# A change to a kernel

A Trainium2 kernel in raw Bass. Each change is traced through the code before it is run; then its result is given, and at the end why.

## The inputs

The reference program's inputs, by name, type and shape:

~~~text
L0_attn_x: float32 [1, 1024, 256]
L0_attn_wq: float32 [256, 2048]
L0_attn_w_down: float32 [256, 128]
L0_attn_w_up: float32 [128, 4096]
L0_attn_wo: float32 [2048, 256]
L0_ffn_router_w: float32 [64, 256]
L0_ffn_w1: float32 [64, 96, 256]
L0_ffn_v1: float32 [64, 96, 256]
L0_ffn_w2: float32 [64, 96, 256]
L0_c: float32 [1, 256]
L0_wmod: float32 [256, 1536]
L1_attn_ln_gamma: float32 [256]
L1_attn_ln_beta: float32 [256]
L1_attn_expand: float32 [1088, 256]
L1_attn_project: float32 [256, 512]
L1_attn_pos_mult: float32 []
L1_ffn_gate_w: float32 [8, 256]
L1_ffn_expert_wg: float32 [8, 352, 256]
L1_ffn_expert_wd: float32 [8, 256, 176]
L1_ffn_shared_wg: float32 [704, 256]
L1_ffn_shared_wd: float32 [256, 352]
L1_c: float32 [1, 256]
L1_wmod: float32 [256, 1536]
~~~

## The kernel

This version passes the check below. Parts that the changes do not touch are left out, as marked.

~~~python
from contextlib import ExitStack
import concourse.bass as bass
from concourse import mybir
F32 = mybir.dt.float32
F32R = mybir.dt.float32r
BF16 = mybir.dt.bfloat16
ALU = mybir.AluOpType
ACT = mybir.ActivationFunctionType
AX = mybir.AxisListType.X
P = 128
T = 1024
NT = T // P
D = 256
KD = D // P
# ... lines 15 to 25 left out
QK1, EXP1 = D // 8, 2 * D
# ... lines 27 to 31 left out
def wait_pos(eng, sem, count):
    if not isinstance(count, int) or count > 0:
        eng.wait_ge(sem, count)
# ... lines 35 to 42 left out
def modulation(nc, src, cst, late, modv, s_col, x_res, load_sem, norm_sems, stats, mv):
    with ExitStack() as ctx:
# ... lines 45 to 49 left out
        ps = [ctx.enter_context(nc.psum_tensor(f"mod_ps{i}", [P, 512], F32)) for i in range(3)]
# ... lines 51 to 53 left out
        with nc.Block() as block:
# ... lines 55 to 68 left out
            def _(act):
                act.wait_ge(c_loaded, 32)
                act.activation(s_col[:], c_col[:], ACT.Silu).then_inc(silu_done, 1)
            @block.tensor
            def _(pe):
                pe.wait_ge(wmod_loaded, 16)
                pe.wait_ge(wide_done, KD)
                for n in range(3):
                    for k in range(KD):
                        mm = pe.matmul(ps[n][:], s_wide[:, k, :], wmod[:, k, n * 512:(n + 1) * 512], start=(k == 0), stop=(k == KD - 1))
                    mm.then_inc(mod_ready, 1)
            @block.vector
            def _(dve):
# ... lines 82 to 87 left out
                for n in range(3):
                    dve.wait_ge(mod_ready, n + 1)
                    dve.tensor_copy(modv[0][:, n * 512:(n + 1) * 512], ps[n][:]).then_inc(mod_copied, 1)
                dve.wait_ge(mod_copied, 3)
                finish_modulation(dve, modv[0][:].rearrange("p (a b d) -> p a b d", a=2, b=3), gneg, gsign, gate_step)
class NormSems:
# ... lines 94 to 150 stand in the diff
        rstd = ctx.enter_context(nc.sbuf_tensor(f"{tag}_rstd", [P, NT], F32))
        h = ctx.enter_context(nc.sbuf_tensor(f"{tag}_h", [P, NT, D], F32))
        cols = ctx.enter_context(nc.sbuf_tensor(f"{tag}_cols", [P, 2, KD], F32))
        ps = [[ctx.enter_context(nc.psum_tensor(f"{tag}_ps{k}{i}", [P, 512], F32)) for i in range(2)] for k in range(KD)]
        col_ps = ctx.enter_context(nc.psum_tensor(f"{tag}_col_ps", [P, 2, KD, P], F32))
        norms, turns, folded = sems.norms, sems.turns, sems.folded
        with nc.Block() as block:
            @block.sync
            def _(sp):
                if loads is not None:
                    loads(sp)
            @block.scalar
            def _(act):
                act.activation(std[:], mv[:, :, 1], ACT.Sqrt, bias=eps_col[:]).then_inc(sems.std, 1)
                act.wait_ge(sems.cols, 2 * folded + 2)
                for t in range(NT):
                    act.wait_ge(sems.turned, turns + t + 1)
                    act.activation(hT[:, 0, t * P:(t + 1) * P], ps[0][t % 2][:, 0:P], ACT.Identity, scale=cols[:, 0, 0:1],
                                   bias=cols[:, 1, 0:1]).then_inc(sems.copied, 1)
            @block.tensor
            def _(pe):
                for j, row in enumerate((scale, shift)):
                    for k in range(KD):
# ... lines 174 to 180 stand in the diff
                    for k in range(KD):
                        mm = pe.transpose(ps[k][t % 2][:, 0:P], h[:, t, k * P:(k + 1) * P], ident[:])
                    mm.then_inc(sems.turned, 1)
            @block.vector
            def _(dve):
                def fold(t):
                    dve.wait_ge(sems.turned, turns + t + 1)
                    dve.tensor_scalar(hT[:, 1, t * P:(t + 1) * P], ps[1][t % 2][:, 0:P], cols[:, 0, 1:2], cols[:, 1, 1:2],
                                      ALU.mult, ALU.add).then_inc(sems.copied_k1, 1)
# ... lines 190 to 204 left out
def latent(nc, hT, ckvT, ckv, w_down, ident):
    with ExitStack() as ctx:
        ps = [ctx.enter_context(nc.psum_tensor(f"lat_ps{i}", [P, 512], F32)) for i in range(4)]
        lat_ready, lat_copied, turned, ckv_copied = (nc.alloc_semaphore("lat_" + n) for n in ("ready", "copied", "turned", "ckv_copied"))
# ... lines 209 to 221 left out
            def _(dve):
                for c in range(2):
                    dve.wait_ge(lat_ready, c + 1)
                    dve.tensor_copy(ckvT[:, c * 512:(c + 1) * 512], ps[c][:]).then_inc(lat_copied, 1)
            @block.scalar
            def _(act):
                for c in range(2):
                    act.wait_ge(turned, c + 1)
                    act.activation(ckv[:, 4 * c:4 * c + 4, :], ps[2 + c][:].rearrange("p (n l) -> p n l", n=4), ACT.Copy).then_inc(ckv_copied, 1)
def attention0(nc, src, hT, ckvT, ckv, outT, wv_t, wo, late_loaded, rope, rope_loaded, ident, mask_w, wide):
    with ExitStack() as ctx:
        def sb(name, shape, dt=F32):
            return ctx.enter_context(nc.sbuf_tensor(name, shape, dt))
# ... lines 235 to 237 left out
        w_hi = [sb(f"w_hi{b}", [P, KD + 1, DH], F32R) for b in range(2)]
        w_lo = [sb(f"w_lo{b}", [P, KD + 1, DH], F32R) for b in range(2)]
        hT_hi, hT_lo = sb("hT_hi", [P, KD, T], F32R), sb("hT_lo", [P, KD, T], F32R)
        ckvT_hi, ckvT_lo = sb("ckvT_hi", [P, T], F32R), sb("ckvT_lo", [P, T], F32R)
        qk_hi = [sb(f"qk_hi{b}", [P, 2, T], F32R) for b in range(2)]
# ... lines 243 to 251 left out
        sems = []
        def sem(n):
            sems.append(nc.alloc_semaphore("a0_" + n))
            return sems[-1]
# ... lines 256 to 302 left out
        def half(j):
            return slice(j // 2 * 512, (j // 2 + 1) * 512)
        with nc.Block() as block:
            @block.sync
            def _(sp):
                def load(h):
                    wait_pos(sp, w_split, h)
                    sp.dma_start(w_qk[:, 0:KD, :], wq_d[:, :, bass.ds(h * DH, DH)]).then_inc(w_ready, 16)
                    sp.dma_start(w_qk[:, KD, :], wk_d[:, bass.ds(h * DH, DH)]).then_inc(w_ready, 16)
                load(0)
                with sp.Fori(1, H) as h:
                    load(h)
# ... lines 315 to 512 left out
    def __init__(self, sb, tok_T, table, wide, w_down):
        self.hT, self.h = tok_T, table[:].rearrange("p a (n d) -> p (a n) d", d=D)
        self.wmod = wide[:, 0:KD * 6 * D].rearrange("p (k n) -> p k n", k=KD)
        self.rw, self.tok_id = w_down[:, 0, :].rearrange("p (k e) -> p k e", k=KD), sb("tok_id", [P, NT, 2], BF16)
        self.ones_b, self.before_b = sb("ones_b", [P, P], BF16), sb("before_b", [P, P], BF16)
def output0(nc, src, done_sems, norm_sems, stats, mv, outT, wo, gate, x_res, scale, shift, routing, ident, eps_col):
    with ExitStack() as ctx:
        wo_hi, wo_lo = (ctx.enter_context(nc.sbuf_tensor(f"wo_{n}", [P, H, D], F32R)) for n in ("hi", "lo"))
        o_hi, o_lo = ([ctx.enter_context(nc.sbuf_tensor(f"o_{n}{i}", [P, H, P], F32R)) for i in range(2)] for n in ("hi", "lo"))
        part = [ctx.enter_context(nc.sbuf_tensor(f"wo_part{i}", [P, D], F32)) for i in range(2)]
        z = [ctx.enter_context(nc.sbuf_tensor(f"wo_z{i}", [P, D], F32)) for i in range(2)]
        std, rstd = (ctx.enter_context(nc.sbuf_tensor(f"wo_{n}", [P, NT], F32)) for n in ("std", "rstd"))
        ps = [ctx.enter_context(nc.psum_tensor(f"wo_ps{i}", [P, 512], F32)) for i in range(2)]
        turn_ps = [ctx.enter_context(nc.psum_tensor(f"wo_turn_ps{i}", [P, 512], F32)) for i in range(4)]
        y_ready, gated, added, hi_done, lo_done, std_done, rstd_done, z_done = (
            nc.alloc_semaphore("wo_" + n) for n in ("ready", "gated", "added", "hi_done", "lo_done", "std_done", "rstd_done", "z_done"))
        loaded, h_stored = nc.alloc_semaphore("r0_loaded"), nc.alloc_semaphore("r0_h_stored")
        routing.loaded, routing.h_stored = loaded, h_stored
        routing.h_rows = nc.dram_tensor("h1_rows", (T, D), F32).ap()
        norms, turns, h, hT = norm_sems.norms, norm_sems.turns, routing.h, routing.hT
# ... lines 533 to 544 left out
            def _(pool):
                nc.clear_and_free_semaphores(done_sems)
# ... lines 547 to 620 left out
        def sb(name, shape, dt=F32):
            return ctx.enter_context(nc.sbuf_tensor(name, shape, dt))
        def sem(n):
            return nc.alloc_semaphore("r0_" + n)
        rw, ones_b, before_b, tok_id, wmod = routing.rw, routing.ones_b, routing.before_b, routing.tok_id, routing.wmod
        hT, loaded, h_stored = routing.hT, routing.loaded, routing.h_stored
# ... lines 627 to 629 left out
        shifted, ex, marked = sb("r_shifted", [P, NT, E0]), sb("r_ex", [P, NT, E0]), sb("r_marked", [P, NT, E0])
# ... lines 631 to 634 left out
        ps = [ctx.enter_context(nc.psum_tensor(f"r_ps{i}", [P, 512], F32)) for i in range(4)]
# ... lines 636 to 647 left out
            def _(sp):
                load.constants(sp)
                for b in range(load.RING):
                    load(sp, b, b)
                sp.wait_ge(h_stored, 16 * NT)
# ... lines 653 to 689 left out
            def _(pool):
                pool.memset(posT[:], 0.0).then_inc(zeroed, 1)
                pool.wait_ge(loaded, 16 * 5)
                pool.tensor_copy(info[:, :, :, 3 * EPB:INFO], tok_id[:].unsqueeze(2).to_broadcast([P, NT, NSB, 2])).then_inc(zeroed, 1)
# ... lines 694 to 726 left out
class ExpertLoads0:
    RING = 4
    def __init__(self, nc, ctx, src, ident):
        def sb(name, shape, dt=F32):
            return ctx.enter_context(nc.sbuf_tensor(name, shape, dt))
        self.src, self.ident = src, ident
# ... lines 733 to 735 left out
        self.slot_c, self.own = sb("slot_c", [P, C0]), sb("e_own", [P, 3 * EPB])
        self.w_ready = [nc.alloc_semaphore(f"e0_w_ready{i}") for i in range(self.RING)]
        self.const_ready, self.y_ready = nc.alloc_semaphore("e0_const_ready"), nc.alloc_semaphore("e0_y_ready")
    def constants(self, sp):
        for dst, name in ((self.sel, "sel_b"), (self.c_col, "c_col"), (self.slot_c, "slot_c"), (self.own, "own_w")):
            sp.dma_start(dst[:], self.src[name]).then_inc(self.const_ready, 16)
    def __call__(self, sp, b, i):
# ... lines 743 to 749 stand in the diff
        def sem(n):
            return nc.alloc_semaphore("e0_" + n)
        w_up, w_dn, sel, c_col = load.w_up, load.w_dn, load.sel, load.c_col
# ... lines 753 to 764 left out
        part = sb("e_part", [P, NT // 2, 2, D])
        gneg, gsign = sb("gneg1", [P, 2, D]), sb("gsign1", [P, 2, D])
        up_ps = ctx.enter_context(nc.psum_tensor("e_up_ps", [P, 512], F32))
        turn_ps = ctx.enter_context(nc.psum_tensor("e_turn_ps", [P, 512], F32))
# ... lines 769 to 780 left out
        def turns(b):
            return real(b - 1) or real(b + 1) or real(b + AHEAD)
        STEPS = range(-AHEAD, NSB + 3)
        with nc.Block() as block:
            @block.sync
# ... lines 786 to 791 stand in the diff
                    wait_pos(pe, back_done, 2 * b + half)
                    pe.matmul(sel_ps[:], sel[:, b, :], posT[:, half * 512:(half + 1) * 512],
                              start=True, stop=True).then_inc(sel_ready, 1)
# ... lines 795 to 841 left out
            def _(act):
                for b in STEPS:
# ... lines 844 to 860 left out
                        ins.then_inc(turn_copied, 1)
                    if real(b - 2):
                        act.wait_ge(y_ready, b - 1)
# ... lines 864 to 869 stand in the diff
                    dve.wait_ge(sel_ready, 2 * b + half + 1)
                    wait_pos(dve, comb_done, b - 3)
                    dve.tensor_scalar(back[b % 4][:, half * 512:(half + 1) * 512], sel_ps[:], c_col[:], None, ALU.is_equal).then_inc(back_done, 1)
                def build_onehot(m):
                    wait_pos(dve, turned, m - 3)
# ... lines 875 to 908 left out
                for q in range(NT // 2):
                    dve.wait_ge(added, q + 1)
                    for t in (2 * q, 2 * q + 1):
                        tile_stats(dve, norm_sems, norm_sems.norms, x_res[:, t, :], stats, mv, t)
            @block.gpsimd
            def _(pool):
                for m in range(NSB):
                    pool.wait_ge(number_done, m + 1)
# ... lines 917 to 1034 stand in the diff
            return ctx.enter_context(nc.sbuf_tensor(name, shape, dt))
        def sem(n):
            return nc.alloc_semaphore("a1_" + n)
# ... lines 1038 to 1042 left out
        part = [sb(f"part1_{i}", [P, 2, D]) for i in range(2)]
# ... lines 1044 to 1047 left out
        w_loaded, s_ready, biased, max_done, exp_done, recip_done, norm_done, pv_done, o_copied, y_ready, y_step, added = (
            sem(n) for n in ("w_loaded", "s_ready", "biased", "max_done", "exp_done", "recip_done", "norm_done", "pv_done",
                             "o_copied", "y_ready", "y_step", "added"))
# ... lines 1051 to 1059 left out
            def _(sp):
                sp.dma_start(proj[:], src["project_t"]).then_inc(w_loaded, 16)
                for b in range(2):
                    weights.load(sp, b, b)
# ... lines 1064 to 1160 left out
        def sb(name, shape, dt=F32):
            return ctx.enter_context(nc.sbuf_tensor(name, shape, dt))
# ... lines 1163 to 1165 left out
        shifted, prob, above, equal, rank, ok, wts = (sb(f"r1_{n}", [P, NT, E1]) for n in
                                                      ("shifted", "prob", "above", "equal", "rank", "ok", "wts"))
        top = sb("r1_top", [P, NT, 8])
        ps = ctx.enter_context(nc.psum_tensor("r1_ps", [P, 512], F32))
        turn_ps = [ctx.enter_context(nc.psum_tensor(f"r1_turn_ps{i}", [P, 512], F32)) for i in range(2)]
# ... lines 1171 to 1199 left out
            def _(pool):
                pool.memset(combT_hi[:].bitcast(F32), 0.0).then_inc(comb_zeroed, 1)
                pool.memset(combT_lo[:].bitcast(F32), 0.0).then_inc(comb_zeroed, 1)
                pool.wait_ge(split_done, 1)
                pool.tensor_tensor(h_lo[:], hT[:], h_hi[:], ALU.subtract).then_inc(split_done, 1)
# ... lines 1205 to 1244 left out
        def sb(name, shape, dt=F32):
            return [ctx.enter_context(nc.sbuf_tensor(f"{name}{i}", shape, dt)) for i in range(2)]
        self.src = src
# ... lines 1248 to 1252 left out
    def load(self, sp, c, b):
        wait_pos(sp, self.up_split, c - 1)
        sp.dma_start(self.wu[b][:], self.src["w_up1"][:, bass.ds(c, 1)].rearrange("p a i -> p (a i)")).then_inc(self.ready[b], 16)
        wait_pos(sp, self.dn_split, c - 1)
        sp.dma_start(self.wd[b][:], self.src["w_dn1"][:, bass.ds(c, 1)].rearrange("p a d -> p (a d)")).then_inc(self.ready[b], 16)
# ... lines 1258 to 1261 left out
def experts1(nc, weights, h_hi, h_lo, combT_hi, combT_lo, gate, x_res, out):
    with ExitStack() as ctx:
        def sb(name, shape, dt=F32):
            return ctx.enter_context(nc.sbuf_tensor(name, shape, dt))
        def sem(n):
            return nc.alloc_semaphore("e1_" + n)
# ... lines 1268 to 1271 left out
        a_hi, a_lo = ([sb(f"a_{n}{i}", [P, T], F32R) for i in range(2)] for n in ("hi", "lo"))
        part = sb("e1_part", [P, NT // 2, 2, D])
        ring = [ctx.enter_context(nc.psum_tensor(f"up1_ps{i}", [P, W], F32)) for i in range(4)]
        sum_ps = ctx.enter_context(nc.psum_tensor("e1_sum_ps", [P, NT // 2, 2, D], F32))
        dn_hi, gate_ready, lin_ready, wt_ready, sil_done, glu_done, act_done, hi_done, lo_done, dn_done, gated, added = (
            sem(n) for n in ("dn_hi", "gate_ready", "lin_ready", "wt_ready", "sil_done", "glu_done", "act_done", "hi_done",
                             "lo_done", "dn_done", "gated", "added"))
# ... lines 1279 to 1290 left out
        with nc.Block() as block:
# ... lines 1292 to 1323 left out
                def product(out, b, g, toks):
                    for k in range(KD):
                        cols = slice((2 * k + g) * P, (2 * k + g + 1) * P)
                        for n, (w, h) in enumerate(((wu_hi, h_hi), (wu_lo, h_hi), (wu_hi, h_lo))):
                            mm = pe.matmul(out[:], w[b][:, cols], h[:, k, toks], start=(k == 0 and n == 0), stop=(k == KD - 1 and n == 2))
                    return mm
# ... lines 1330 to 1371 left out
            def _(dve):
# ... lines 1373 to 1393 left out
                for q in range(NT // 2):
                    dve.tensor_tensor(part[:, q], sum_ps[:, q], gate.unsqueeze(1).to_broadcast([P, 2, D]), ALU.mult).then_inc(gated, 1)
                dve.wait_ge(gated, NT // 2)
# ... lines 1397 to 1403 stand in the diff
        posT = sb("posT", [P, T], BF16)
# ... lines 1405 to 1418 stand in the diff
        combT_hi, combT_lo = sb("combT_hi", [P, T], F32R), sb("combT_lo", [P, T], F32R)
        rw = sb("rw1", [P, KD, E1])
        with nc.sbuf_tensor("h3T", [P, KD, T], F32) as hT:
            rw_loaded = nc.alloc_semaphore("r1_loaded")
            norm_turned(nc, "ln4", norm_sems, x_res, row(1, 4), row(1, 3), hT, mv, ident, eps_col,
# ... lines 1424 to 1450 stand in the diff
        def _(sp):
            sp.dma_start(out.rearrange("o (n p) d -> p (o n) d", p=P), x[:]).then_inc(stored, 16)
            sp.wait_ge(stored, 16)
def build(nc, src, out, stop=99):
    with ExitStack() as ctx:
        def sb(name, shape, dt=F32):
            return ctx.enter_context(nc.sbuf_tensor(name, shape, dt))
        x_res = sb("x_res", [P, NT, D])
        modv = [sb("modv0", [P, 6 * D])]
        ident, ident_b = sb("ident", [P, P]), sb("ident_b", [P, P], BF16)
        mask_b = sb("mask_b", [P, P], BF16)
        eps_col = sb("eps_col", [P, 1])
        s_col = sb("s_col", [P, 2, KD])
        stats, mv = sb("stats", [P, NT, 6]), sb("mv", [P, NT, 2])
        x_loaded = nc.alloc_semaphore("x_loaded")
        norm_sems = NormSems(nc)
        def row(l, j):
            return modv[l][:, j * D:(j + 1) * D]
# ... lines 1469 to 1472 left out
        routing = Routing(sb, tok_T, table, wide, w_down)
        with ExitStack() as inner:
# ... lines 1475 to 1477 left out
            with ExitStack() as first:
                mask_w = first.enter_context(nc.sbuf_tensor("mask_w", [P, T], BF16))
                rope, hT = table, tok_T
# ... lines 1481 to 1483 left out
                modulation(nc, src, consts + [(w_down[:], "w_down_p")],
                           [(wo[:], "wo_p", late_loaded), (wv_t[:], "wv_t", late_loaded), (mask_w[:], "mask_w", rope_loaded), (rope[:], "rope", rope_loaded)],
                           modv, s_col, x_res, x_loaded, norm_sems, stats, mv)
                norm_turned(nc, "ln0", norm_sems, x_res, row(0, 1), row(0, 0), hT, mv, ident, eps_col)
                latent(nc, hT, ckvT, ckv, w_down, ident)
                done_sems = attention0(nc, src, hT, ckvT, ckv, outT, wv_t, wo, late_loaded, rope, rope_loaded, ident, mask_w, wide)
# ... lines 1490 to 1496 stand in the diff
    import numpy as np
    a = {k: np.ascontiguousarray(v) for k, v in inputs.items()}
    f32 = np.float32
# ... lines 1500 to 1522 left out
        "slot_c": np.tile(np.arange(C0, dtype=f32), (P, 1)),
# ... lines 1524 to 1529 left out
    rel = np.arange(T, dtype=f32)[None, :] - np.arange(P, dtype=f32)[:, None] - f32(T - P)
# ... lines 1531 to 1537 left out
    expand = a["L1_attn_expand"]
    expand = np.concatenate([expand[:QK1]] * 3 + [expand[QK1:2 * QK1]] * 3 + [expand[2 * QK1:]])
    out |= {
# ... lines 1541 to 1547 stand in the diff
    return {k: np.ascontiguousarray(v) for k, v in out.items()}
def kernel(**inputs):
    import concourse.bacc as _bacc
# ... lines 1551 to 1554 left out
    src = {n: nc.dram_tensor(f"in_{n}", a.shape, _mybir.dt.from_np(a.dtype), kind="ExternalInput").ap() for n, a in arrays.items()}
# ... lines 1556 to 1559 left out
~~~

## The check

Each version is built for the chip and then run in the instruction-level simulator with its race detector on. The run must end, and the outputs must be finite and agree with the reference within bounds. A version can fail by a data race, a semaphore race, a deadlock, NaN or inf, wrong values, a read of memory that it has not written, or a refusal by the build. The simulator fills memory that was never written with NaN and refuses most reads of bytes that still belong to an earlier tile.

## Change 1, to the kernel above

~~~diff
--- before.py
+++ after.py
@@ -94,57 +94,11 @@
     def __init__(self, nc):
         self.stats, self.mv, self.std, self.rstd, self.z, self.h, self.turned, self.copied, self.copied_k1, self.cols = (
             nc.alloc_semaphore("ln_" + n) for n in ("stats", "mv", "std", "rstd", "z", "h", "turned", "copied", "copied_k1", "cols"))
-        self.norms = self.turns = self.folded = self.tiled = 0
+        self.norms = self.turns = self.folded = self.tiled = self.inside = 0
 def tile_stats(dve, sems, norm, x_t, stats, mv, t):
     dve.bn_stats(stats[:, t, :], x_t).then_inc(sems.stats, 1)
     dve.wait_ge(sems.stats, norm * NT + t + 1)
     dve.bn_aggr(mv[:, t, :], stats[:, t, :]).then_inc(sems.mv, 1)
-def norm_tiles(nc, tag, sems, x, scale, shift, h, mv, eps_col, hT=None, ident=None, loads=None, next_stats=None):
-    with ExitStack() as ctx:
-        std = ctx.enter_context(nc.sbuf_tensor(f"{tag}_std", [P, NT], F32))
-        rstd = ctx.enter_context(nc.sbuf_tensor(f"{tag}_rstd", [P, NT], F32))
-        z = ctx.enter_context(nc.sbuf_tensor(f"{tag}_z", [P, NT, D], F32))
-        ps = [ctx.enter_context(nc.psum_tensor(f"{tag}_ps{i}", [P, 512], F32)) for i in range(4)]
-        norms, turns = sems.norms, sems.turns
-        with nc.Block() as block:
-            @block.sync
-            def _(sp):
-                if loads is not None:
-                    loads(sp)
-            @block.vector
-            def _(dve):
-                for t in range(NT):
-                    dve.scalar_tensor_tensor(z[:, t, :], x[:, t, :], mv[:, t, 0:1], scale, ALU.subtract, ALU.mult).then_inc(sems.z, 1)
-                    if t == 1:
-                        dve.wait_ge(sems.std, norms - sems.tiled + 1)
-                        dve.reciprocal(rstd[:], std[:]).then_inc(sems.rstd, 1)
-                dve.wait_ge(sems.rstd, norms - sems.tiled + 1)
-                for t in range(NT):
-                    dve.wait_ge(sems.z, (norms - sems.folded - sems.tiled) * NT + t + 1)
-                    dve.scalar_tensor_tensor(h[:, t, :], z[:, t, :], rstd[:, t:t + 1], shift, ALU.mult, ALU.add).then_inc(sems.h, 1)
-                    if next_stats is not None:
-                        dve.wait_ge(sems.h, norms * NT + t + 1)
-                        tile_stats(dve, sems, norms + 1, h[:, t, :], *next_stats, t)
-            @block.scalar
-            def _(act):
-                act.activation(std[:], mv[:, :, 1], ACT.Sqrt, bias=eps_col[:]).then_inc(sems.std, 1)
-                if hT is not None:
-                    for t in range(NT):
-                        act.wait_ge(sems.turned, turns + t + 1)
-                        act.activation(hT[:, :, t * P:(t + 1) * P], ps[t % 4][:, 0:KD * P].rearrange("p (k c) -> p k c", k=KD),
-                                       ACT.Copy).then_inc(sems.copied, 1)
-            @block.tensor
-            def _(pe):
-                if hT is not None:
-                    for t in range(NT):
-                        pe.wait_ge(sems.h, norms * NT + t + 1)
-                        if t >= 4:
-                            pe.wait_ge(sems.copied, turns + t - 3)
-                        for k in range(KD):
-                            mm = pe.transpose(ps[t % 4][:, k * P:(k + 1) * P], h[:, t, k * P:(k + 1) * P], ident[:])
-                        mm.then_inc(sems.turned, 1)
-    sems.norms += 1
-    sems.turns += NT if hT is not None else 0
 def norm_turned(nc, tag, sems, x, scale, shift, hT, mv, ident, eps_col, loads=None):
     with ExitStack() as ctx:
         std = ctx.enter_context(nc.sbuf_tensor(f"{tag}_std", [P, NT], F32))
@@ -174,7 +128,7 @@
                         mm = pe.transpose(col_ps[:, j, k, :], row[:, k * P:(k + 1) * P], ident[:])
                 mm.then_inc(sems.cols, 1)
                 for t in range(NT):
-                    pe.wait_ge(sems.h, norms * NT + t + 1)
+                    pe.wait_ge(sems.h, (norms - sems.inside) * NT + t + 1)
                     if t >= 2:
                         pe.wait_ge(sems.copied, turns + t - 1)
                         pe.wait_ge(sems.copied_k1, folded * NT + t - 1)
@@ -743,7 +697,7 @@
         wait_pos(sp, self.y_ready, b - self.RING + 1)
         sp.dma_start(self.w_up[i][:], self.src["w_up0"][:, bass.ds(b * EPB, EPB)]).then_inc(self.w_ready[i], 16)
         sp.dma_start(self.w_dn[i][:], self.src["w_dn0"][:, bass.ds(b * EPB, EPB)]).then_inc(self.w_ready[i], 16)
-def experts0(nc, src, load, norm_sems, stats, mv, h_rows, place, info, slot_c, own, posT, mod1, gate, x_res):
+def experts0(nc, src, load, pw, norm_sems, stats, mv, h_rows, place, info, slot_c, own, posT, mod1, gate, x_res):
     with ExitStack() as ctx:
         def sb(name, shape, dt=F32):
             return ctx.enter_context(nc.sbuf_tensor(name, shape, dt))
@@ -786,6 +740,8 @@
             def _(sp):
                 for b in range(load.RING, NSB):
                     load(sp, b, b % load.RING)
+                    if b == load.RING + 3:
+                        pw.load(sp)
             @block.tensor
             def _(pe):
                 def select(b, half):
@@ -864,6 +820,10 @@
                         act.wait_ge(wcol_done, b - 1)
                         wait_pos(act, comb_done, b - 3)
                         act.activation(y_hi[b % 2][:], y_ps[:, 0:D], ACT.Copy, scale=wcol[:, b - 2:b - 1]).then_inc(hi_done, 1)
+                    if 12 <= b < 16:
+                        k, cols = pw.part(b - 12)
+                        act.wait_ge(pw.w_loaded, 16)
+                        act.activation(pw.hi[:, k, cols], pw.w[:, k, cols], ACT.Copy).then_inc(pw.hi_done, 1)
             @block.vector
             def _(dve):
                 def map_back(b, half):
@@ -917,118 +877,282 @@
                     wait_pos(pool, turned, m - 4 + AHEAD)
                     pool.indirect_dma_start(slots_x[m % 4][:], None, h_rows[:, :],
                                             bass.IndirectOffsetOnAxis(ap=number[:, m:m + 1], axis=0)).then_inc(x_loaded[m % 4], 16)
+                for n in range(4):
+                    k, cols = pw.part(n)
+                    pool.wait_ge(pw.hi_done, n + 1)
+                    pool.tensor_tensor(pw.lo[:, k, cols], pw.w[:, k, cols], pw.hi[:, k, cols], ALU.subtract).then_inc(pw.lo_done, 1)
                 for q in range(NT // 2):
                     pool.wait_ge(gated, q + 1)
                     x = x_res[:, 2 * q:2 * q + 2, :]
                     pool.tensor_tensor(x, x, part[:, q], ALU.add).then_inc(added, 1)
-def project1(nc, w_loaded, pos_loaded, w, pm, hT, qT, kT, value, catT, bias, mask_b):
-    VAL, PRE = EXP1 - D, EXP1
+class ProjectWeights1:
+    def __init__(self, nc, ctx, src):
+        def sb(name, shape, dt=F32):
+            return ctx.enter_context(nc.sbuf_tensor(name, shape, dt))
+        self.src = src
+        cols = 6 * QK1 + 2 * EXP1
+        self.w = sb("expand", [P, KD, cols])
+        self.hi, self.lo = sb("expand_hi", [P, KD, cols], F32R), sb("expand_lo", [P, KD, cols], F32R)
+        self.pm, self.bias, self.ln_cols = sb("pm", [P, 1]), sb("bias", [P, T]), sb("ln_cols", [P, 2, KD])
+        self.w_loaded, self.rest_loaded, self.hi_done, self.lo_done = (
+            nc.alloc_semaphore("w1p_" + n) for n in ("w_loaded", "rest_loaded", "hi_done", "lo_done"))
+    def load(self, sp):
+        sp.dma_start(self.w[:], self.src["expand_t"]).then_inc(self.w_loaded, 16)
+        sp.dma_start(self.pm[:], self.src["pos_mult"].to_broadcast([P, 1])).then_inc(self.rest_loaded, 16)
+        sp.dma_start(self.ln_cols[:], self.src["ln_cols"]).then_inc(self.rest_loaded, 16)
+        sp.dma_start(self.bias[:], self.src["rel"]).then_inc(self.rest_loaded, 16)
+    def part(self, n):
+        k, half = n // 2, n % 2
+        cols = self.w.shape[2] // 2
+        return k, slice(half * cols, (half + 1) * cols)
+def project1(nc, norm_sems, x_res, scale, shift, stats, mv, eps_col, ident, pw, hm, qT, kT, value, catT, mask_b):
+    VAL, PRE = 6 * QK1 + EXP1 - D, EXP1
+    LIN = 6 * QK1
+    HT = NT // 2
     with ExitStack() as ctx:
         def sb(name, shape, dt=F32):
             return ctx.enter_context(nc.sbuf_tensor(name, shape, dt))
         def sem(n):
             return nc.alloc_semaphore("p1_" + n)
+        z = [sb(f"p1_z{i}", [P, D]) for i in range(6)]
+        xhat = [sb(f"p1_xhat{i}", [P, D]) for i in range(4)]
+        mv2, std2, rstd2 = sb("mv2", [P, NT, 2]), sb("p1_std2", [P, NT]), sb("p1_rstd2", [P, NT])
+        std3, rstd3, nmr3 = sb("p1_std3", [P, NT]), sb("p1_rstd3", [P, NT]), sb("p1_nmr3", [P, NT])
+        hT = sb("h2T", [P, KD, T])
         gate_v = [sb(f"gate_v{i}", [P, D]) for i in range(2)]
         gate_l = [sb(f"gate_l{i}", [P, 512]) for i in range(2)]
         pos_e, pos_l, pos_s = sb("pos_e", [P, 2]), sb("pos_l", [P, 1]), sb("pos_s", [P, 2])
+        h_hi, h_lo = sb("h2_hi", [P, KD, T], F32R), sb("h2_lo", [P, KD, T], F32R)
         ps = [ctx.enter_context(nc.psum_tensor(f"p1_ps{i}", [P, 512], F32)) for i in range(8)]
-        h_hi, h_lo = sb("h2_hi", [P, KD, T], F32R), sb("h2_lo", [P, KD, T], F32R)
-        w_hi, w_lo = sb("expand_hi", [P, KD, 2 * EXP1], F32R), sb("expand_lo", [P, KD, 2 * EXP1], F32R)
-        w_v = w[:, :, 6 * QK1:]
+        std2_done, rstd2_done, z_done, hm_done, std3_done, rstd3_done, nmr3_done, xhat_done, turned, fold0_done, fold1_done, h_hi_done, h_lo_done = (
+            sem(n) for n in ("std2_done", "rstd2_done", "z_done", "hm_done", "std3_done", "rstd3_done", "nmr3_done", "xhat_done",
+                             "turned", "fold0_done", "fold1_done", "h_hi_done", "h_lo_done"))
         pos_abs, pos_ln, pos_step = (sem(n) for n in ("pos_abs", "pos_ln", "pos_step"))
-        hi_done, lo_done, qk_hi = (sem(n) for n in ("hi_done", "lo_done", "qk_hi"))
-        qk_ready, qk_copied, v_ready, v_gate, v_done, l_ready, l_gate, l_done = (
-            sem(n) for n in ("qk_ready", "qk_copied", "v_ready", "v_gate", "v_done", "l_ready", "l_gate", "l_done"))
+        qk_ready, qk_hi, qk_copied, v_ready, v_gate, v_done, l_ready, l_gate, l_done = (
+            sem(n) for n in ("qk_ready", "qk_hi", "qk_copied", "v_ready", "v_gate", "v_done", "l_ready", "l_gate", "l_done"))
+        norm2, norm3 = norm_sems.norms, norm_sems.norms + 1
+        def half(c):
+            return slice(c * 512, (c + 1) * 512)
+        def turn_bank(t, k):
+            return ps[4 + k] if t in (1, 3) else ps[6 + k]
+        def qk_bank(j, c):
+            return ps[4 * c + j]
+        def v_bank(t):
+            return ps[2 + t] if t < HT else ps[t - HT]
+        def l_banks(c, n):
+            return (ps[2 * n], ps[2 * n + 1]) if c == 0 else (ps[4 + 2 * n], ps[5 + 2 * n])
         with nc.Block() as block:
+            @block.vector
+            def _(dve):
+                def shifted(t):
+                    if t >= 6:
+                        dve.wait_ge(hm_done, t - 5)
+                    dve.scalar_tensor_tensor(z[t % 6][:], x_res[:, t, :], mv[:, t, 0:1], scale, ALU.subtract, ALU.mult).then_inc(z_done, 1)
+                def normed(t):
+                    dve.wait_ge(z_done, t + 1)
+                    dve.scalar_tensor_tensor(hm[:, t, :], z[t % 6][:], rstd2[:, t:t + 1], shift, ALU.mult, ALU.add).then_inc(hm_done, 1)
+                    dve.wait_ge(hm_done, t + 1)
+                    tile_stats(dve, norm_sems, norm3, hm[:, t, :], stats, mv2, t)
+                def factors(g):
+                    two = slice(2 * g, 2 * g + 2)
+                    dve.wait_ge(std3_done, g + 1)
+                    dve.reciprocal(rstd3[:, two], std3[:, two]).then_inc(rstd3_done, 1)
+                    dve.wait_ge(rstd3_done, g + 1)
+                    dve.scalar_tensor_tensor(nmr3[:, two], mv2[:, two, 0], -1.0, rstd3[:, two], ALU.mult, ALU.mult).then_inc(nmr3_done, 1)
+                def fold(t):
+                    dve.wait_ge(turned, t + 1)
+                    dve.tensor_scalar(hT[:, 1, t * P:(t + 1) * P], turn_bank(t, 1)[:, 0:P], pw.ln_cols[:, 0, 1:2], pw.ln_cols[:, 1, 1:2],
+                                      ALU.mult, ALU.add).then_inc(fold1_done, 1)
+                def low(c):
+                    dve.wait_ge(h_hi_done, c + 1)
+                    dve.tensor_tensor(h_lo[:, :, half(c)], hT[:, :, half(c)], h_hi[:, :, half(c)], ALU.subtract).then_inc(h_lo_done, 1)
+                def qk_rest(c):
+                    for j in range(2):
+                        rows = slice(QK1, 2 * QK1) if j else slice(2 * QK1, 3 * QK1)
+                        dve.wait_ge(qk_hi, 2 * c + j + 1)
+                        part = (kT if j else qT)[rows, half(c)]
+                        dve.scalar_tensor_tensor(part, qk_bank(j, c)[rows, :], 1.0 if j else QK1 ** -0.5, part,
+                                                 ALU.mult, ALU.subtract).then_inc(qk_copied, 1)
+                def values(c):
+                    for t in range(HT * c, HT * (c + 1)):
+                        dve.wait_ge(v_gate, t + 1)
+                        dve.tensor_tensor(value[:, t, :], gate_v[t % 2][:], v_bank(t)[:, 0:D], ALU.mult).then_inc(v_done, 1)
+                def linears(c):
+                    for n in range(2):
+                        dve.wait_ge(l_gate, 2 * c + n + 1)
+                        dve.tensor_tensor(catT[:, n, half(c)], gate_l[n][:], l_banks(c, n)[0][:], ALU.mult).then_inc(l_done, 1)
+                dve.wait_ge(pw.rest_loaded, 48)
+                for t in range(4):
+                    shifted(t)
+                dve.wait_ge(std2_done, 1)
+                dve.reciprocal(rstd2[:], std2[:]).then_inc(rstd2_done, 1)
+                dve.wait_ge(rstd2_done, 1)
+                normed(0)
+                normed(1)
+                normed(2)
+                factors(0)
+                normed(3)
+                shifted(4)
+                factors(1)
+                shifted(5)
+                fold(0)
+                fold(1)
+                normed(4)
+                fold(2)
+                fold(3)
+                normed(5)
+                low(0)
+                factors(2)
+                shifted(6)
+                normed(6)
+                shifted(7)
+                normed(7)
+                fold(4)
+                factors(3)
+                fold(5)
+                dve.scalar_tensor_tensor(pos_e[:, 0:1], pw.pm[:], -1.0, pw.pm[:], ALU.mult, ALU.min).then_inc(pos_abs, 1)
+                dve.tensor_scalar(pos_s[:, 0:1], pw.pm[:], 0.0, None, ALU.max).then_inc(pos_step, 1)
+                fold(6)
+                fold(7)
+                low(1)
+                qk_rest(0)
+                values(0)
+                dve.wait_ge(pos_step, 1)
+                dve.wait_ge(pos_ln, 2)
+                dve.tensor_tensor(pos_s[:, 1:2], pos_s[:, 0:1], pos_l[:], ALU.add).then_inc(pos_step, 1)
+                dve.wait_ge(pos_step, 2)
+                dve.tensor_scalar(pw.bias[:], pw.bias[:], pos_s[:, 1:2], None, ALU.mult).then_inc(pos_step, 1)
+                dve.wait_ge(pos_step, 3)
+                dve.tensor_tensor(pw.bias[:, T - P:T], pw.bias[:, T - P:T], mask_b[:], ALU.add).then_inc(pos_step, 1)
+                linears(0)
+                qk_rest(1)
+                values(1)
+                linears(1)
+            @block.scalar
+            def _(act):
+                def deviation(g):
+                    two = slice(2 * g, 2 * g + 2)
+                    act.wait_ge(norm_sems.mv, norm3 * NT + 2 * g + 2)
+                    act.activation(std3[:, two], mv2[:, two, 1], ACT.Sqrt, bias=eps_col[:]).then_inc(std3_done, 1)
+                def scaled(g):
+                    act.wait_ge(nmr3_done, g + 1)
+                    for t in (2 * g, 2 * g + 1):
+                        if t >= 4:
+                            act.wait_ge(turned, t - 3)
+                        act.activation(xhat[t % 4][:], hm[:, t, :], ACT.Identity, scale=rstd3[:, t:t + 1],
+                                       bias=nmr3[:, t:t + 1]).then_inc(xhat_done, 1)
+                def fold(t):
+                    act.wait_ge(turned, t + 1)
+                    act.activation(hT[:, 0, t * P:(t + 1) * P], turn_bank(t, 0)[:, 0:P], ACT.Identity, scale=pw.ln_cols[:, 0, 0:1],
+                                   bias=pw.ln_cols[:, 1, 0:1]).then_inc(fold0_done, 1)
+                def high(c):
+                    act.wait_ge(fold0_done, HT * (c + 1))
+                    act.wait_ge(fold1_done, HT * (c + 1))
+                    act.activation(h_hi[:, :, half(c)], hT[:, :, half(c)], ACT.Copy).then_inc(h_hi_done, 1)
+                def qk_high(c):
+                    for j in range(2):
+                        act.wait_ge(qk_ready, 2 * c + j + 1)
+                        act.activation((kT if j else qT)[:, half(c)], qk_bank(j, c)[0:3 * QK1, :], ACT.Copy,
+                                       scale=1.0 if j else QK1 ** -0.5).then_inc(qk_hi, 1)
+                def value_gates(c):
+                    for t in range(HT * c, HT * (c + 1)):
+                        act.wait_ge(v_ready, t + 1)
+                        if t >= 2:
+                            act.wait_ge(v_done, t - 1)
+                        act.activation(gate_v[t % 2][:], v_bank(t)[:, D:2 * D], ACT.Gelu).then_inc(v_gate, 1)
+                def linear_gates(c):
+                    for n in range(2):
+                        act.wait_ge(l_ready, 2 * c + n + 1)
+                        wait_pos(act, l_done, 2 * c + n - 1)
+                        act.activation(gate_l[n][:], l_banks(c, n)[1][:], ACT.Gelu).then_inc(l_gate, 1)
+                act.activation(std2[:], mv[:, :, 1], ACT.Sqrt, bias=eps_col[:]).then_inc(std2_done, 1)
+                act.wait_ge(pw.rest_loaded, 48)
+                deviation(0)
+                deviation(1)
+                scaled(0)
+                scaled(1)
+                for t in range(4):
+                    fold(t)
+                high(0)
+                deviation(2)
+                scaled(2)
+                deviation(3)
+                fold(4)
+                fold(5)
+                scaled(3)
+                fold(6)
+                fold(7)
+                high(1)
+                qk_high(0)
+                act.wait_ge(pos_abs, 1)
+                act.activation(pos_e[:, 1:2], pos_e[:, 0:1], ACT.Exp).then_inc(pos_ln, 1)
+                act.wait_ge(pos_ln, 1)
+                act.activation(pos_l[:], pos_e[:, 1:2], ACT.Ln, bias=1.0).then_inc(pos_ln, 1)
+                value_gates(0)
+                linear_gates(0)
+                qk_high(1)
+                value_gates(1)
+                linear_gates(1)
             @block.tensor
             def _(pe):
-                pe.wait_ge(w_loaded, 16)
+                def turn(t):
+                    pe.wait_ge(xhat_done, t + 1)
+                    before = t if t >= 5 else t - 1
+                    wait_pos(pe, fold0_done, before)
+                    wait_pos(pe, fold1_done, before)
+                    for k in range(KD):
+                        mm = pe.transpose(turn_bank(t, k)[:, 0:P], xhat[t % 4][:, k * P:(k + 1) * P], ident[:])
+                    mm.then_inc(turned, 1)
                 def product(out, lhs, lhs_cols, rhs, rhs_cols):
                     for k in range(KD):
                         for n, (a, b) in enumerate(((0, 0), (0, 1), (1, 0))):
                             mm = pe.matmul(out, lhs[a][:, k, lhs_cols], rhs[b][:, k, rhs_cols],
                                            start=(k == 0 and n == 0), stop=(k == KD - 1 and n == 2))
                     return mm
-                for j in range(2):
-                    for c in range(2):
-                        for k in range(KD):
-                            mm = pe.matmul(ps[2 * j + c][0:3 * QK1, :], w[:, k, 3 * j * QK1:3 * (j + 1) * QK1],
-                                           hT[:, k, c * 512:(c + 1) * 512], start=(k == 0), stop=(k == KD - 1))
-                        mm.then_inc(qk_ready, 1)
-                pe.wait_ge(lo_done, 2)
-                for t in range(NT):
-                    if t >= 2:
-                        pe.wait_ge(v_done, t - 1)
+                def qk(j, c):
+                    product(qk_bank(j, c)[0:3 * QK1, :], (pw.hi, pw.lo), slice(3 * j * QK1, 3 * (j + 1) * QK1),
+                            (h_hi, h_lo), half(c)).then_inc(qk_ready, 1)
+                def values(t):
+                    if t >= 2 * HT - 2:
+                        pe.wait_ge(l_done, 2)
+                    elif t >= HT:
+                        pe.wait_ge(l_done, 1)
                     for g in range(2):
-                        mm = product(ps[4 + t % 2][:, g * D:(g + 1) * D], (h_hi, h_lo), slice(t * P, (t + 1) * P),
-                                     (w_hi, w_lo), slice(VAL + g * PRE, VAL + g * PRE + D))
+                        mm = product(v_bank(t)[:, g * D:(g + 1) * D], (h_hi, h_lo), slice(t * P, (t + 1) * P),
+                                     (pw.hi, pw.lo), slice(VAL + g * PRE, VAL + g * PRE + D))
                     mm.then_inc(v_ready, 1)
-                for q in range(4):
-                    c, half = q // 2, q % 2
-                    pe.wait_ge(qk_copied, 4)
-                    if q >= 2:
-                        pe.wait_ge(l_done, q - 1)
+                def linear(c, n):
                     for g in range(2):
-                        mm = product(ps[2 * (q % 2) + g][:], (w_hi, w_lo), slice(g * PRE + c * P, g * PRE + (c + 1) * P),
-                                     (h_hi, h_lo), slice(half * 512, (half + 1) * 512))
+                        mm = product(l_banks(c, n)[g][:], (pw.hi, pw.lo), slice(LIN + g * PRE + n * P, LIN + g * PRE + (n + 1) * P),
+                                     (h_hi, h_lo), half(c))
                     mm.then_inc(l_ready, 1)
-            @block.scalar
-            def _(act):
-                act.wait_ge(w_loaded, 16)
-                act.activation(w_hi[:], w_v, ACT.Copy).then_inc(hi_done, 1)
-                act.activation(h_hi[:], hT[:], ACT.Copy).then_inc(hi_done, 1)
-                act.wait_ge(pos_abs, 1)
-                act.activation(pos_e[:, 1:2], pos_e[:, 0:1], ACT.Exp).then_inc(pos_ln, 1)
-                act.wait_ge(pos_ln, 1)
-                act.activation(pos_l[:], pos_e[:, 1:2], ACT.Ln, bias=1.0).then_inc(pos_ln, 1)
-                for j in range(2):
-                    for c in range(2):
-                        act.wait_ge(qk_ready, 2 * j + c + 1)
-                        act.activation((kT if j else qT)[:, c * 512:(c + 1) * 512], ps[2 * j + c][0:3 * QK1, :], ACT.Copy,
-                                       scale=1.0 if j else QK1 ** -0.5).then_inc(qk_hi, 1)
-                for t in range(NT):
-                    act.wait_ge(v_ready, t + 1)
-                    if t >= 2:
-                        act.wait_ge(v_done, t - 1)
-                    act.activation(gate_v[t % 2][:], ps[4 + t % 2][:, D:2 * D], ACT.Gelu).then_inc(v_gate, 1)
-                for q in range(4):
-                    act.wait_ge(l_ready, q + 1)
-                    if q >= 2:
-                        act.wait_ge(l_done, q - 1)
-                    act.activation(gate_l[q % 2][:], ps[2 * (q % 2) + 1][:], ACT.Gelu).then_inc(l_gate, 1)
-            @block.gpsimd
-            def _(pool):
-                pool.wait_ge(hi_done, 1)
-                pool.tensor_tensor(w_lo[:], w_v, w_hi[:], ALU.subtract).then_inc(lo_done, 1)
-            @block.vector
-            def _(dve):
-                dve.wait_ge(pos_loaded, 32)
-                dve.scalar_tensor_tensor(pos_e[:, 0:1], pm[:], -1.0, pm[:], ALU.mult, ALU.min).then_inc(pos_abs, 1)
-                dve.tensor_scalar(pos_s[:, 0:1], pm[:], 0.0, None, ALU.max).then_inc(pos_step, 1)
-                dve.wait_ge(pos_step, 1)
-                dve.wait_ge(pos_ln, 2)
-                dve.tensor_tensor(pos_s[:, 1:2], pos_s[:, 0:1], pos_l[:], ALU.add).then_inc(pos_step, 1)
-                dve.wait_ge(hi_done, 2)
-                dve.tensor_tensor(h_lo[:], hT[:], h_hi[:], ALU.subtract).then_inc(lo_done, 1)
-                for j in range(2):
-                    rows = slice(QK1, 2 * QK1) if j else slice(2 * QK1, 3 * QK1)
-                    for c in range(2):
-                        dve.wait_ge(qk_hi, 2 * j + c + 1)
-                        part = (kT if j else qT)[rows, c * 512:(c + 1) * 512]
-                        dve.scalar_tensor_tensor(part, ps[2 * j + c][rows, :], 1.0 if j else QK1 ** -0.5, part,
-                                                 ALU.mult, ALU.subtract).then_inc(qk_copied, 1)
-                dve.wait_ge(pos_step, 2)
-                dve.tensor_scalar(bias[:], bias[:], pos_s[:, 1:2], None, ALU.mult).then_inc(pos_step, 1)
-                dve.wait_ge(pos_step, 3)
-                dve.tensor_tensor(bias[:, T - P:T], bias[:, T - P:T], mask_b[:], ALU.add).then_inc(pos_step, 1)
-                for t in range(NT):
-                    dve.wait_ge(v_gate, t + 1)
-                    dve.tensor_tensor(value[:, t, :], gate_v[t % 2][:], ps[4 + t % 2][:, 0:D], ALU.mult).then_inc(v_done, 1)
-                for q in range(4):
-                    c, half = q // 2, q % 2
-                    dve.wait_ge(l_gate, q + 1)
-                    dve.tensor_tensor(catT[:, c, half * 512:(half + 1) * 512], gate_l[q % 2][:], ps[2 * (q % 2)][:],
-                                      ALU.mult).then_inc(l_done, 1)
+                for t in range(4):
+                    turn(t)
+                pe.wait_ge(pw.lo_done, 4)
+                pe.wait_ge(h_lo_done, 1)
+                qk(0, 0)
+                qk(1, 0)
+                turn(4)
+                for t in range(HT):
+                    values(t)
+                    if t < HT - 1:
+                        turn(HT + 1 + t)
+                pe.wait_ge(qk_copied, 2)
+                linear(0, 0)
+                pe.wait_ge(v_done, 2)
+                linear(0, 1)
+                pe.wait_ge(h_lo_done, 2)
+                pe.wait_ge(v_done, 4)
+                qk(0, 1)
+                qk(1, 1)
+                for t in range(HT, NT):
+                    values(t)
+                pe.wait_ge(qk_copied, 4)
+                linear(1, 0)
+                linear(1, 1)
+    norm_sems.norms += 2
+    norm_sems.tiled += 2
+    norm_sems.inside += 2
 def attend1(nc, src, weights, norm_sems, stats, mv, qT, kT, value, catT, bias, hm, gate, x_res, ident):
     with ExitStack() as ctx:
         def sb(name, shape, dt=F32):
@@ -1397,7 +1521,7 @@
                 for q in range(2, NT // 2):
                     x = x_res[:, 2 * q:2 * q + 2, :]
                     dve.tensor_tensor(x, x, part[:, q], ALU.add).then_inc(added_late, 1)
-def rest(nc, src, norm_sems, stats, mv, x_res, row, modv, s_col, ident, mask_b, eps_col, out, stop, routing):
+def rest(nc, src, pw, norm_sems, stats, mv, x_res, row, modv, s_col, ident, mask_b, eps_col, out, stop, routing):
     with ExitStack() as ctx:
         def sb(name, shape, dt=F32):
             return ctx.enter_context(nc.sbuf_tensor(name, shape, dt))
@@ -1405,14 +1529,14 @@
         place, info = sb("place", [P, NT, E0]), sb("info", [P, NT, NSB, INFO], BF16)
         load = ExpertLoads0(nc, ctx, src, ident)
         route0(nc, load, routing, s_col, modv[1][:], info, place, posT, ident)
-        experts0(nc, src, load, norm_sems, stats, mv, routing.h_rows, place, info, load.slot_c, load.own, posT, modv[1][:], row(0, 5), x_res)
+        experts0(nc, src, load, pw, norm_sems, stats, mv, routing.h_rows, place, info, load.slot_c, load.own, posT, modv[1][:], row(0, 5), x_res)
     if stop < 3:
         return
     with ExitStack() as ctx:
         def sb(name, shape, dt=F32):
             return ctx.enter_context(nc.sbuf_tensor(name, shape, dt))
         weights = ExpertWeights1(nc, ctx, src)
-        layer1(nc, src, norm_sems, stats, mv, x_res, row, ident, mask_b, eps_col, weights)
+        layer1(nc, src, pw, norm_sems, stats, mv, x_res, row, ident, mask_b, eps_col, weights)
         if stop < 4:
             return
         h_hi, h_lo = sb("h3_hi", [P, KD, T], F32R), sb("h3_lo", [P, KD, T], F32R)
@@ -1424,27 +1548,14 @@
                         lambda sp: sp.dma_start(rw[:], src["gate_t"]).then_inc(rw_loaded, 16))
             route1(nc, rw_loaded, rw, hT, combT_hi, combT_lo, h_hi, h_lo, ident)
         experts1(nc, weights, h_hi, h_lo, combT_hi, combT_lo, row(1, 5), x_res, out)
-def layer1(nc, src, norm_sems, stats, mv, x_res, row, ident, mask_b, eps_col, weights):
+def layer1(nc, src, pw, norm_sems, stats, mv, x_res, row, ident, mask_b, eps_col, weights):
     with ExitStack() as ctx:
         def sb(name, shape, dt=F32):
             return ctx.enter_context(nc.sbuf_tensor(name, shape, dt))
-        rows = sb("ln_rows", [P, 2, D])
-        hm, hT, mv2 = sb("hm", [P, NT, D]), sb("h2T", [P, KD, T]), sb("mv2", [P, NT, 2])
+        hm = sb("hm", [P, NT, D])
         qT, kT, value, catT = sb("q1T", [3 * QK1, T], F32R), sb("k1T", [3 * QK1, T], F32R), sb("value", [P, NT, D]), sb("catT", [P, 4, T])
-        bias = sb("bias", [P, T])
-        w, pm = sb("expand", [P, KD, 6 * QK1 + 2 * EXP1]), sb("pm", [P, 1])
-        rows_loaded, w_loaded, pos_loaded = (nc.alloc_semaphore("p1_" + n) for n in ("rows_loaded", "w_loaded", "pos_loaded"))
-        def load_rows(sp):
-            sp.dma_start(rows[:, 0, :], src["ln_gamma"].to_broadcast([P, D])).then_inc(rows_loaded, 16)
-            sp.dma_start(rows[:, 1, :], src["ln_beta"].to_broadcast([P, D])).then_inc(rows_loaded, 16)
-            sp.dma_start(w[:], src["expand_t"]).then_inc(w_loaded, 16)
-            sp.dma_start(pm[:], src["pos_mult"].to_broadcast([P, 1])).then_inc(pos_loaded, 16)
-            sp.dma_start(bias[:], src["rel"]).then_inc(pos_loaded, 16)
-            sp.wait_ge(rows_loaded, 32)
-        norm_tiles(nc, "ln2", norm_sems, x_res, row(1, 1), row(1, 0), hm, mv, eps_col, loads=load_rows, next_stats=(stats, mv2))
-        norm_turned(nc, "ln3", norm_sems, hm, rows[:, 0, :], rows[:, 1, :], hT, mv2, ident, eps_col)
-        project1(nc, w_loaded, pos_loaded, w, pm, hT, qT, kT, value, catT, bias, mask_b)
-        attend1(nc, src, weights, norm_sems, stats, mv, qT, kT, value, catT, bias, hm, row(1, 2), x_res, ident)
+        project1(nc, norm_sems, x_res, row(1, 1), row(1, 0), stats, mv, eps_col, ident, pw, hm, qT, kT, value, catT, mask_b)
+        attend1(nc, src, weights, norm_sems, stats, mv, qT, kT, value, catT, pw.bias, hm, row(1, 2), x_res, ident)
 def store(nc, x, out):
     with nc.semaphore("stored") as stored, nc.Block() as block:
         @block.sync
@@ -1490,7 +1601,8 @@
             output0(nc, src, done_sems, norm_sems, stats, mv, outT, wo, row(0, 2), x_res, row(0, 4), row(0, 3), routing, ident, eps_col)
         if stop > 1:
             modv.append(sb("modv1", [P, 6 * D]))
-            rest(nc, src, norm_sems, stats, mv, x_res, row, modv, s_col, ident, mask_b, eps_col, out, stop, routing)
+            pw = ProjectWeights1(nc, ctx, src)
+            rest(nc, src, pw, norm_sems, stats, mv, x_res, row, modv, s_col, ident, mask_b, eps_col, out, stop, routing)
         if stop < 4:
             store(nc, x_res, out)
 def laid_out(inputs):
@@ -1541,7 +1653,7 @@
         "expand_t": expand.reshape(-1, KD, P).transpose(2, 1, 0), "rel": rel,
         "project_t": a["L1_attn_project"].reshape(D, 4, P).transpose(2, 1, 0),
         "pos_mult": a["L1_attn_pos_mult"].reshape(1, 1),
-        "ln_gamma": a["L1_attn_ln_gamma"].reshape(1, D), "ln_beta": a["L1_attn_ln_beta"].reshape(1, D),
+        "ln_cols": np.stack([a["L1_attn_ln_gamma"].reshape(KD, P), a["L1_attn_ln_beta"].reshape(KD, P)]).transpose(2, 0, 1),
         "gate_t": a["L1_ffn_gate_w"].reshape(E1, KD, P).transpose(2, 1, 0),
         "w_up1": np.concatenate([up, pick], axis=2), "w_dn1": wd.reshape(NC1, P, D).transpose(1, 0, 2),
     }
~~~

### Trace

1. The diff, in order:
 - `NormSems` gains `inside`.
 - `norm_tiles` goes.
 - `norm_turned`'s PE wait on `sems.h` subtracts `inside`.
 - `experts0` takes `pw`: SP calls `pw.load` at b == 7, ACT splits weights at steps 12 to 15, and Pool makes `pw.lo`.
 - `ProjectWeights1` is new.
 - `project1` is rewritten with both norms inside, eight banks and new semaphores.
 - `rest`, `layer1` and `build` pass `pw`; `ln_cols` replaces gamma and beta.

2. Semaphore bases. The removed `norm_tiles` waited `sems.std` at `norms - sems.tiled + 1`, and `sems.z` at `(norms - folded - tiled) * NT`. With ln0 folded and output0 tiled, `project1` starts at norms 2, folded 1, tiled 1. It leaves norms 4, tiled 3, inside 2. For ln4, does `sems.h` match? The base is (4-2)*8 = 16, the increments of ln0 and output0. A std wait of form `norms - tiled + 1` gives 2, ln0's one plus ln4's own. `turned` and `copied` use `turns`, which `project1` leaves alone and whose semaphores it does not increment; `copied_k1` and `cols` use `folded`, now 1, with ln0 their only incrementer. `stats` and `mv` still get eight increments per norm: experts0 uses norm 2, `norm3` is 3, and attend1 starts at 4. The DVE lines of `norm_turned` are left out, but these bases agree.

3. Weight prefetch. SP at b = 7 runs `load(7)`, waiting `y_ready` >= 4, then four DMAs with no waits of their own. ACT at b = 12 waits `w_loaded` 16, which block 3's output alone gates, so no cycle closes. Are all four parts reached? That needs NSB > 7 and NSB + 3 > 15; NSB's value is not printed. Part 0 covers k=0, columns 0:608; part 3 covers k=1, columns 608:1216; the total 192 + 1024 = 1216 is covered. Pool waits `hi_done` n+1 and reads `pw.w`, ordered after the DMA through ACT. Its subtract is SBUF to SBUF, legal for an engine without PSUM. It follows the gather loop, and nothing that loop or ACT needs waits behind it. `rest_loaded` sums to 48 from three DMAs, and both readers wait for the full 48.

4. Norm order on DVE. `shifted(0..3)` fill z0 to z3, `rstd2` waits std2, and `normed(0..2)` raise mv past base+2. `factors(0)` waits `std3_done` 1, from `deviation(0)`, which waits base+2: satisfied. `factors(1)` needs base+4, after `normed(3)`. `factors(2)` needs base+6; `normed(5)` precedes it. `factors(3)` needs base+8; `normed(7)` precedes it. `shifted(6)` reuses z0 after `hm_done` >= 1; `shifted(7)` reuses z1 after 2. ACT reads `hm` in `scaled(g)`: `nmr3_done` g+1 follows `std3_done`, which follows the mv wait, so `hm`, `rstd3` and `nmr3` are all covered. The Trainium skill's VectorE page warns that the DRAIN after every DVE op does not protect a same-engine read after write; `z_done`, `hm_done` and `rstd3_done` supply such waits here.

5. Does the middle cross-wait lock? ACT's `fold(0..3)` needs `turned` 1 to 4; `turn(2)` needs both folds >= 1, `turn(3)` >= 2. DVE does `fold(0)`, `fold(1)`, `normed(4)`, `fold(2)`, `fold(3)` with nothing waiting on later ACT work. `high(0)` waits 4 of each fold, `low(0)` waits `h_hi_done` 1, then PE goes through qk to `turn(4)`. That needs xhat 5: `scaled(2)`, after `factors(2)`, which follows `low(0)`. `turn(5)` needs folds >= 5: ACT `fold(4)` follows `deviation(3)` (mv base+8, done before DVE `fold(4)`). `scaled(3)` needs `factors(3)`, placed before DVE `fold(5)`; ACT's `fold(5)` needs only `turned` 6. The chain moves. xhat reuse at t = 4 waits `turned` 1, at t = 7 `turned` 4: exact.

6. Banks.
 - Turns use 6,7 for 0, 2, 4 to 7 and 4,5 for 1, 3. `turn(4)` waits folds >= 3 (tile 2), `turn(7)` waits 7 (tile 6).
 - qk c=0 writes 0,1. `values(0..3)` write 2 to 5; banks 4,5 were read by folds 1 and 3, both behind `h_lo_done` 1.
 - `linear(0,0)` on 0,1 waits `qk_copied` 2; `linear(0,1)` on 2,3 waits `v_done` 2.
 - qk c=1 on 4,5 waits `v_done` 4.
 - `values(4)`, `values(5)` on 0,1 wait `l_done` 1; `values(6)`, `values(7)` on 2,3 wait 2.
 - `linear(1,0)` on 4,5 waits `qk_copied` 4; `linear(1,1)` on 6,7 follows `h_lo_done` 2, hence eight folds.

7. Two accumulation groups share each value bank (columns 0:256 and 256:512). The Trainium skill's PSUM page says `first_mm` clears bits, not data, over the bank; group g=0 is finished when g=1 starts, so its sums survive. ACT and DVE on one bank are chained: DVE waits `qk_hi` or `v_gate`; linears read separate banks. Fold reads bank k=0 on ACT, k=1 on DVE.

8. The tail. DVE `qk_rest(0)` waits `qk_hi`, issued after `high(1)`, which needs DVE `fold(7)`, earlier. `values(0)` alternates with `value_gates(0)` through `v_done` t-1. `pos_abs` precedes ACT's Exp, and DVE waits `pos_ln` 2. `linear_gates` wait `l_done` 2c+n-1: for c=1, n=0 that is 1, freeing gate_l0. `qk_ready` order (0,0), (1,0), (0,1), (1,1) matches 2c+j+1 on both readers. Nothing blocks.

9. Values. `nmr3` = mean * -1 * rstd, and Identity gives (hm - mean) * rstd. `ln_cols` stacks [2,KD,P] and transposes to [P,2,KD], matching `ln_cols[:, 0, k]`. `VAL` = 192+256 and `LIN` = 192 match the old offset view. `catT[:, n, half(c)]` takes columns n*128, as before. The q and k products move from fp32 to hi/lo in three terms, dropping only lo*lo.

10. Space. `pw` holds 3 * 9728 + 4096 + 20 = 33300 bytes a partition through experts0 and to the end. `project1`'s own growth is about 11 KiB net. The other allocations are left out, so no total can be formed; this is the main open risk. Eight PSUM tensors fill eight banks, with those of other phases scoped out. New semaphores add about a dozen.

11. Weighing: no fault appears in the order, banks or counts. The riskiest new access is `linear(1,1)` writing banks 6,7 last read by `fold(7)`; `pe.wait_ge(h_lo_done, 2)` closes it through `high(1)`. SBUF space in experts0 and the unprinted NSB remain unconfirmed. The forecast is a pass.

Verdict before the run: it passes the check (chance of passing: 82 in 100).

### Result

The version passed the check. It also gave the right result on a Trainium2 chip.

## Why change 1 passed

A near version failed with a data race:

~~~text
PsumBankConflict: PSUM bank conflict (core 0): Activation READ(p1_ps6) and the earlier DVE READ(p1_ps6) both use PSUM bank 6, partitions 0-31, and nothing orders them: the earlier instruction is DVE instruction #1026 and engine Activation is only synchronized with DVE instructions through #1024.
[cut]
~~~

From that version to this one (the hunks that bear on the fault; one other is left out):

~~~diff
--- before.py
+++ after.py
@@ -925,5 +925,4 @@
         h_hi, h_lo = sb("h2_hi", [P, KD, T], F32R), sb("h2_lo", [P, KD, T], F32R)
         ps = [ctx.enter_context(nc.psum_tensor(f"p1_ps{i}", [P, 512], F32)) for i in range(8)]
-        turn_ps = ps[6:8]
         std2_done, rstd2_done, z_done, hm_done, std3_done, rstd3_done, nmr3_done, xhat_done, turned, fold0_done, fold1_done, h_hi_done, h_lo_done = (
             sem(n) for n in ("std2_done", "rstd2_done", "z_done", "hm_done", "std3_done", "rstd3_done", "nmr3_done", "xhat_done",
@@ -935,4 +934,6 @@
         def half(c):
             return slice(c * 512, (c + 1) * 512)
+        def turn_bank(t, k):
+            return ps[4 + k] if t in (1, 3) else ps[6 + k]
         def qk_bank(j, c):
             return ps[4 * c + j]
@@ -961,5 +962,5 @@
                 def fold(t):
                     dve.wait_ge(turned, t + 1)
-                    dve.tensor_scalar(hT[:, 1, t * P:(t + 1) * P], turn_ps[t % 2][:, P:2 * P], pw.ln_cols[:, 0, 1:2], pw.ln_cols[:, 1, 1:2],
+                    dve.tensor_scalar(hT[:, 1, t * P:(t + 1) * P], turn_bank(t, 1)[:, 0:P], pw.ln_cols[:, 0, 1:2], pw.ln_cols[:, 1, 1:2],
                                       ALU.mult, ALU.add).then_inc(fold1_done, 1)
                 def low(c):
@@ -1043,5 +1044,5 @@
                 def fold(t):
                     act.wait_ge(turned, t + 1)
-                    act.activation(hT[:, 0, t * P:(t + 1) * P], turn_ps[t % 2][:, 0:P], ACT.Identity, scale=pw.ln_cols[:, 0, 0:1],
+                    act.activation(hT[:, 0, t * P:(t + 1) * P], turn_bank(t, 0)[:, 0:P], ACT.Identity, scale=pw.ln_cols[:, 0, 0:1],
                                    bias=pw.ln_cols[:, 1, 0:1]).then_inc(fold0_done, 1)
                 def high(c):
@@ -1097,9 +1098,9 @@
                 def turn(t):
                     pe.wait_ge(xhat_done, t + 1)
-                    if t >= 2:
-                        pe.wait_ge(fold0_done, t - 1)
-                        pe.wait_ge(fold1_done, t - 1)
+                    before = t if t >= 5 else t - 1
+                    wait_pos(pe, fold0_done, before)
+                    wait_pos(pe, fold1_done, before)
                     for k in range(KD):
-                        mm = pe.transpose(turn_ps[t % 2][:, k * P:(k + 1) * P], xhat[t % 4][:, k * P:(k + 1) * P], ident[:])
+                        mm = pe.transpose(turn_bank(t, k)[:, 0:P], xhat[t % 4][:, k * P:(k + 1) * P], ident[:])
                     mm.then_inc(turned, 1)
                 def product(out, lhs, lhs_cols, rhs, rhs_cols):
~~~

The easiest place to break is the pair of folds after each transpose: ACT and DVE both wait only `turned` t + 1, so nothing orders them against each other. They are safe because they read different banks. `turn_bank(t, k)` returns `ps[4 + k] if t in (1, 3) else ps[6 + k]`, so ACT reads k = 0 (bank tensor 4 or 6) and DVE reads k = 1 (5 or 7).

In the near version, `turn_ps = ps[6:8]` and both engines read `turn_ps[t % 2]`: ACT columns `0:P`, DVE columns `P:2 * P`. For even t both read `p1_ps6`. The message names exactly Activation READ and DVE READ of `p1_ps6`, bank 6, partitions 0-31, with ACT synchronized only through #1024 while the DVE read is #1026. The tile is not named; the pair is likely the two folds of one even tile, since in the printed code ACT reads `ps[6]` nowhere else.

The deciding rule comes from the message and the Trainium skill's PSUM page: two engines on one bank and quadrant collide, read against read and disjoint columns included.

The two-bank layout makes tiles 4 to 7 reuse one pair. `before = t if t >= 5 else t - 1` holds `turn(5)` until both folds of tile 4 are done.

The trace in hindsight. Step 7 decided it with "Fold reads bank k=0 on ACT, k=1 on DVE", and step 6 closed the reuse of those banks. Step 10 is false in "`project1`'s own growth is about 11 KiB net": new tensors are 10240 (z, xhat) + 224 (mv2 and five [P, NT]) + 8192 (hT) = 18656 bytes, minus 16384 for the removed `w_hi` and `w_lo`, giving 2272. The pass settles the space doubt and that the weight steps 12 to 15 are reached, as NSB was not printed. Step 2 rested on left-out lines for output0's place in the norm counts and for attend1.

To carry over. When one transposed tile's halves are consumed by ScalarE and VectorE on the same wait, check that the halves lie in different PSUM banks, since disjoint columns of one bank still collide, even for two reads; then recount the reuse waits of those banks.
